# A change to a kernel

A Trainium2 kernel in raw Bass. Each change is traced through the code before it is run; then its result is given, and at the end why.

## The inputs

From the reference program:

~~~python
kernel_name = 'mk_gnn_preln_d4_gnn_r32_34ef06'
~~~

The reference program's inputs, by name, type and shape:

~~~text
x: float32 [3125, 256]
src: int32 [53125]
dst: int32 [53125]
edge_attr_4: float32 [53125, 4]
edge_attr_64: float32 [53125, 64]
L0_gnn_gamma: float32 [256]
L0_gnn_beta: float32 [256]
L0_gnn_W1: float32 [256, 256]
L0_gnn_a_src1: float32 [4, 64]
L0_gnn_a_dst1: float32 [4, 64]
L0_gnn_b1: float32 [256]
L0_gnn_W2: float32 [256, 256]
L0_gnn_a_src2: float32 [8, 32]
L0_gnn_a_dst2: float32 [8, 32]
L0_gnn_b2: float32 [256]
L0_gnn_Wu: float32 [512, 256]
L0_gnn_bu: float32 [256]
L1_gnn_mlp_w: float32 [5, 512, 256]
L1_gnn_mlp_b: float32 [5, 256]
L1_gnn_ew1: float32 [5, 1, 128]
L1_gnn_ew2: float32 [5, 3, 128]
L1_gnn_bn_g: float32 [5, 256]
L1_gnn_bn_b: float32 [5, 256]
L2_gnn_W: float32 [256, 256]
L2_gnn_b: float32 [256]
L3_gnn_W1: float32 [256, 576]
L3_gnn_b1: float32 [256]
L3_gnn_W2: float32 [256, 256]
L3_gnn_b2: float32 [256]
L3_gnn_W_ih: float32 [768, 256]
L3_gnn_b_ih: float32 [768]
L3_gnn_W_hh: float32 [768, 256]
L3_gnn_b_hh: float32 [768]
~~~

## The kernel

This version passes the check below. Parts that the changes do not touch are left out, as marked.

~~~python
from contextlib import ExitStack
import numpy as np
import concourse.bass as bass
from concourse import mybir
F32 = mybir.dt.float32
F16 = mybir.dt.float16
BF16 = mybir.dt.bfloat16
I32 = mybir.dt.int32
U32 = mybir.dt.uint32
ALU = mybir.AluOpType
ACT = mybir.ActivationFunctionType
AX = mybir.AxisListType
# ... lines 13 to 106 left out
def program(nc, a, out):
    top = ExitStack()
    with top:
# ... lines 110 to 121 left out
        def is_first(j):
            return isinstance(j, int) and j == 0
# ... lines 124 to 135 left out
        ident_bf = sb("ident_bf", [P, P], BF16)
# ... lines 137 to 162 left out
        mask = sb("mask", [P, 2, 2 * P], BF16, early)
# ... lines 164 to 188 left out
        with ExitStack() as ctx:
# ... lines 190 to 203 left out
            with nc.Block() as block:
# ... lines 205 to 225 left out
                def _(dve):
# ... lines 227 to 235 left out
                    o.did(nc.vector.tensor_scalar(ident_bf[:], iota_row[:], pidx[:, 0:1], None, ALU.is_equal))
# ... lines 237 to 257 left out
                def _(pe):
                    pe.wait_ge(hist_zero, 1)
                    pe.nop().then_inc(hots_used, 2)
                    with pe.Fori(0, HJ // HB) as b:
                        pe.wait_ge(hots_ready, b + 1)
                        for j in range(HB):
                            last = nc.tensor.matmul(
                                hist[:], lo_hot[:, bass.ds(b % 2, 1), j, :].rearrange("p o n -> p (o n)"),
                                hi_hot[:, bass.ds(b % 2, 1), j, :].rearrange("p o n -> p (o n)"),
                                start=False, stop=True, skip_group_check=True)
# ... lines 268 to 331 left out
        with ExitStack() as ctx:
# ... lines 333 to 387 left out
            with nc.Block() as block:
# ... lines 389 to 462 left out
                def _(dve):
# ... lines 464 to 512 left out
                    o.did(nc.vector.memset(mask[:, 0, P:], 1.0))
                    o.did(nc.vector.memset(mask[:, 1, 0:P], LATE))
                    o.did(TS(mask[:, 0, 0:P], lower[:], LATE - 1.0, 1.0, ALU.mult, ALU.add))
                    o.did(TS(mask[:, 1, P:], lower[:], LATE - 1.0, 1.0, ALU.mult, ALU.add))
# ... lines 517 to 544 left out
                    for c in range(PRE):
                        if c >= 4:
                            o.need(n - 3)
                        n = o.did(nc.vector.scalar_tensor_tensor(
                            pre_same[:, c % 4, :], pre_rep[:, c // 4, c % 4 // 2 * (2 * P):(c % 4 // 2 + 1) * (2 * P)], key_raw[:, c:c + 1],
                            mask[:, c % 2, :], ALU.is_equal, ALU.mult, accum_out=number_pre[:, c:c + 1]))
# ... lines 551 to 599 left out
        with ExitStack() as ctx:
# ... lines 601 to 669 left out
            with nc.Block() as block:
# ... lines 671 to 681 left out
                def _(pe):
                    def turn(t):
                        pe.wait_ge(z_ready, t + 1)
                        if t >= 2:
                            pe.wait_ge(zT_sb, t - 1)
                        for k in range(2):
                            m = nc.tensor.transpose(p_zT[t % 2][:, k, :], zs[:, t % 2, k * P:(k + 1) * P], ident[:])
                        m.then_inc(zT_ps, 1)
                    turn(0)
                    for t in range(NT):
                        if t + 1 < NT:
                            turn(t + 1)
# ... lines 694 to 733 left out
        def within(j, ahead):
            return not isinstance(j, int) or j + ahead < GROUPS
        with ExitStack() as ctx:
# ... lines 737 to 739 left out
            with ExitStack() as inner:
# ... lines 741 to 766 left out
                p_out = [ps(f"p_out{q}", [P, 2, 512], F32, inner) for q in range(2)]
                rows_in = [sem(f"a_rows_in{r}") for r in range(4)]
                rep_in = [sem(f"a_rep_in{q}") for q in range(2)]
                (idx_ready, scores_ready, turned_in, run_ready, run_turned, rhs_ready, hot_ready, away_ready, tops, fall_ready, hi_ready,
                 scale_ready, hotT_ready, tab_ready, arg_ready, weight_ready, msg_ready, sums_ready, added, place_ready,
                 keys_used, apart_ready, g_order) = (sem("a_" + x) for x in (
                     "idx_ready", "scores_ready", "turned_in", "run_ready", "run_turned", "rhs_ready", "hot_ready", "away_ready", "tops",
                     "fall_ready", "hi_ready", "scale_ready", "hotT_ready", "tab_ready", "arg_ready", "weight_ready", "msg_ready",
                     "sums_ready", "added", "place_ready", "keys_used", "apart_ready", "order"))
# ... lines 776 to 779 left out
                with nc.Block() as block:
                    @block.sync
                    def _(sp):
                        def work(g, k, i):
                            q = k % 2
                            first, n = PARTS[k]
                            if not (isinstance(g, int) and g < 2):
# ... lines 787 to 800 left out
                    def _(act):
                        def indices(g, r):
                            nc.scalar.copy(idx[r][:], src_step[:, bass.ds(g * U, U)]).then_inc(idx_ready, 1)
                        def take_scores(g, r, i):
                            act.wait_ge(rows_in[r], i * 64 + 64)
                            if not (isinstance(g, int) and g == 0):
                                act.wait_ge(turned_in, g)
                            nc.scalar.copy(scores[:].rearrange("p (u h) -> p u h", u=U), slots(r)).then_inc(scores_ready, 1)
                        def edge_hot(g, r):
                            if not (isinstance(g, int) and g < 4):
                                act.wait_ge(sums_ready, g - 3)
                            if not (isinstance(g, int) and g == 0):
# ... lines 813 to 830 left out
                        def work(j, k, i):
                            act.wait_ge(arg_ready, j + 1)
                            nc.scalar.activation(slots(k), zz[:], ACT.Exp).then_inc(weight_ready, 1)
                            if within(j, 2):
                                take_scores(j + 2, *after(k, i, 2))
                            if within(j, 1):
                                r, n = after(k, i, 1)
                                node_hot(j + 1, r % 2, n * 2 + r // 2)
                            if within(j, 2):
                                edge_hot(j + 2, (k + 2) % 4)
                            if within(j, 4):
                                indices(j + 4, k)
                            if within(j, 1):
                                rescale(j + 1, (k + 1) % 2)
                            if isinstance(j, int) and j == 3:
# ... lines 846 to 857 left out
                        rounds(act, work)
                    @block.gpsimd
                    def _(pool):
                        def gather(r, u):
                            nc.gpsimd.indirect_dma_start(
                                rows[r][:, u, :], None, att_dram,
                                bass.IndirectOffsetOnAxis(ap=idx[r][:, u:u + 1].bitcast(U32), axis=0)).then_inc(rows_in[r], 16)
                        def pair(r, n, before):
                            pool.wait_ge(placed, before * 16)
                            pool.nop().then_inc(waits_passed, 1)
                            for c in range(2):
                                nc.gpsimd.indirect_dma_start(
                                    count_dram, bass.IndirectOffsetOnAxis(ap=place[r][:, n, c:c + 1].bitcast(U32), axis=0),
                                    number[r][:, 2 * n + c:2 * n + c + 1], None, compute_op=ALU.add).then_inc(placed, 16)
                        def work(j, k, i):
                            ahead = within(j, 3)
                            r, before = (k + 3) % 4, i * BODY + PRE + PARTS[k][0]
                            pool.wait_ge(place_ready, j + 1)
                            if k % 2 == 0:
                                pair(k, 0, before)
                            if ahead:
                                pool.wait_ge(idx_ready, j + 4)
                                if not is_first(j):
                                    pool.wait_ge(sums_ready, j)
                                pool.nop().then_inc(waits_passed, 1)
                                gather(r, 0)
                                if k % 2 == 0:
                                    gather(r, 1)
                            if k % 2 == 0:
                                pair(k, 1, before + 2)
                            else:
                                pair(k, 0, before)
                                if ahead:
                                    gather(r, 1)
                            if ahead:
                                gather(r, 2)
                                gather(r, 3)
                        for g in range(3):
                            pool.wait_ge(idx_ready, g + 1)
                            for u in range(U):
                                gather(g, u)
                        rounds(pool, work)
                        pool.wait_ge(placed, CH * 16)
                        pool.wait_ge(blank_out, 16)
                    @block.tensor
                    def _(pe):
                        def turn(g):
                            pe.wait_ge(scores_ready, g + 1)
                            if not is_first(g):
                                pe.wait_ge(run_ready, g)
                            pe.nop().then_inc(waits_passed, 1)
                            nc.tensor.transpose(p_in[:], scores[:], ident[:]).then_inc(turned_in, 1)
                        def turn_back(g):
                            pe.wait_ge(run_ready, g + 1)
                            if not is_first(g):
                                pe.wait_ge(rhs_ready, g)
                            nc.tensor.matmul(p_run[:].rearrange("p u h -> p (u h)"), run[:], ident[0:U * HW, 0:U * HW],
                                             start=True, stop=True).then_inc(run_turned, 1)
                        def node_tops(g, r):
                            pe.wait_ge(rhs_ready, g + 1)
                            pe.wait_ge(hot_ready, g + 1)
                            if not is_first(g):
                                pe.wait_ge(hi_ready, g)
                            for u in range(U):
                                m = nc.tensor.matmul(p_top[:, u, :], hot[r][:, u, :], rhs[:, u, :], start=True, stop=True)
                            m.then_inc(tops, 1)
                        def look_up(g, tile):
                            pe.wait_ge(hotT_ready, g + 1)
                            pe.wait_ge(hi_ready, g + 1)
                            if not is_first(g):
                                pe.wait_ge(arg_ready, g)
                            for u in range(U):
                                m = nc.tensor.matmul(p_tab[:, u, :], hotT[:, u, :],
                                                     tab[:, bass.ds(tile, 1), :].rearrange("p o h -> p (o h)"), start=True, stop=True)
                            m.then_inc(tab_ready, 1)
                        def add_up(j, k, u):
                            q = k % 2
                            pe.wait_ge(msg_ready, j * U + u + 1)
                            for side in range(2):
                                m = nc.tensor.matmul(p_out[q][:, side, 0:HALF], hot[k][:, u, :], rows[k][:, u, side * HALF:(side + 1) * HALF],
# ... lines 938 to 954 stand in the diff
                            for k in range(4):
                                work(i * 4 + k, k, tiles)
                        turn(0)
                        turn_back(0)
                        node_tops(0, 0)
                        look_up(0, read_registers(nc, group_table, 0, 1, ET.PE, NT - 1)[0])
                        body(0, False)
                        with pe.Fori(1, GROUPS // 4 - 1) as i:
                            body(i, False)
                        body(GROUPS // 4 - 1, True)
                    @block.vector
                    def _(dve):
                        o = Order(dve, g_order)
                        TT, TS, STT = nc.vector.tensor_tensor, nc.vector.tensor_scalar, nc.vector.scalar_tensor_tensor
                        lo, hi = tab[:, :, 0:HW], tab[:, :, HW:]
                        own_slots = acc[:, :, 0:SUMS].rearrange("p t (h c) -> p t h c", h=HW)[:, :, :, HEAD - 1]
                        o.link(TT(hi, own_slots, lo, ALU.add))
                        o.did(nc.vector.memset(own_slots, 1.0))
                        o.did(nc.vector.memset(acc[:, :, SUMS:], 0.0))
                        o.link(STT(hi, hi, 0.2, hi, ALU.mult, ALU.max))
                        def flat(ap):
                            return ap.rearrange("p o s -> p (o s)")
                        def over(ap, n):
                            return ap.unsqueeze(2).broadcast_to([P, HW, n])
                        def run_up(g, q, i):
                            dve.wait_ge(rep_in[q], i * 96 + 96)
                            dve.wait_ge(turned_in, g + 1)
                            nc.vector.tensor_tensor_scan(run[:], pen[q][:], p_in[:], -BIG, ALU.add, ALU.max).then_inc(run_ready, 1)
                        def run_ends(g):
                            grp = bass.ds(g * U, U)
                            dve.wait_ge(run_turned, g + 1)
                            TS(rhs[:, :, HW], last_step[:, grp], PRESENT, None, ALU.mult)
                            TT(rhs[:, :, 0:HW], p_run[:], last_step[:, grp].unsqueeze(2).broadcast_to([P, U, HW]), ALU.mult).then_inc(rhs_ready, 1)
                        def no_edge(g):
                            dve.wait_ge(tops, g + 1)
                            return TS(absent[:], p_top[:, :, HW], -PRESENT, None, ALU.add)
                        def node_max():
                            return TT(found[:], p_top[:, :, 0:HW], absent[:].unsqueeze(2).broadcast_to([P, U, HW]), ALU.add)
                        def group_max():
                            return nc.vector.tensor_reduce(best[:], found[:].rearrange("p u h -> p h u"), AX.X, ALU.max)
                        def with_own(tile):
                            return TT(best[:], best[:], flat(tab[:, bass.ds(tile, 1), 0:HW]), ALU.add)
                        def bent():
                            return STT(best[:], best[:], 0.2, best[:], ALU.mult, ALU.max)
                        def top_of(tile):
                            return TT(best[:], best[:], flat(tab[:, bass.ds(tile, 1), HW:]), ALU.max)
                        def falls(g, q, tile):
                            TT(fall[q][:], flat(tab[:, bass.ds(tile, 1), HW:]), best[:], ALU.subtract).then_inc(fall_ready, 1)
                        def new_top(g, tile):
                            dve.wait_ge(fall_ready, g + 1)
                            TT(flat(tab[:, bass.ds(tile, 1), HW:]), best[:], best[:], ALU.max).then_inc(hi_ready, 1)
                        def alike(g, k, i, n):
                            first, count = PARTS[k]
                            if n == 0 and not (isinstance(g, int) and g < 4):
                                dve.wait_ge(placed, i * (BODY * 16) + (PRE + first + count - BODY) * 16)
                            one = STT(same[:, n, :], key_rep[k % 2][:, n // 2 * 2:n // 2 * 2 + 2, :].rearrange("p u e -> p (u e)"),
                                      column(key_raw, i * BODY + (PRE + first + n)), mask[:, n % 2, :], ALU.is_equal, ALU.mult,
                                      accum_out=number[k][:, n:n + 1])
                            if n == count - 1:
                                one.then_inc(keys_used, 1)
                        def if_first(g, k, i):
                            first, n = PARTS[k]
                            dve.wait_ge(keys_used, g + 1)
                            return STT(place_f[:, 0:n // 2, :].rearrange("p n c -> p (n c)"), number[k][:, 0:n], 0.0,
                                       key_off[:, bass.ds(i * (BODY // 2) + (PRE + first) // 2, n // 2), :].rearrange("p n c -> p (n c)"),
                                       ALU.is_gt, ALU.mult)
                        def at_place(k):
                            n = PARTS[k][1] // 2
                            TT(place[k][:, 0:n, :], place_f[:, 0:n, :], own_place[:].unsqueeze(1).broadcast_to([P, n, 2]),
                               ALU.add).then_inc(place_ready, 1)
                        def edge_places(k, i):
                            if k == 0:
                                return TS(own_tile[:], src_tile[:], column(iota_row, i), None, ALU.is_equal)
                            if k == 1:
                                return nc.vector.tensor_tensor_scan(run_place[:], own_tile[:], own_tile[:], column(offset, i), ALU.add, ALU.max)
                            if k == 2:
                                return TT(run_place[:], run_place[:], own_tile[:], ALU.mult)
                            return TT(place_sum[:], place_sum[:], run_place[:], ALU.add)
                        def weigh(j, k, u):
                            row = heads(rows[k][:, u, 0:SUMS])
                            TT(row[:, :, 0:HEAD - 1], row[:, :, 0:HEAD - 1], row[:, :, HEAD - 1:].broadcast_to([P, HW, HEAD - 1]),
                               ALU.mult).then_inc(msg_ready, 1)
                        def scale_sums(j, q, tile):
                            dve.wait_ge(sums_ready, j + 1)
                            dve.wait_ge(scale_ready, j + 1)
                            if not is_first(j):
                                dve.wait_ge(added, j)
                            own = heads(flat(acc[:, bass.ds(tile, 1), 0:SUMS]))
                            return o.did(TT(own, own, over(scale[q][:], HEAD), ALU.mult))
                        def add_sums(j, q, tile):
                            own = flat(acc[:, bass.ds(tile, 1), :]).rearrange("p (s n) -> p s n", s=2)
                            TT(own, own, p_out[q][:, :, 0:HALF], ALU.add).then_inc(added, 1)
                        def work(j, k, i, tile_before, tile_after):
                            o.enter(j)
                            q, k1, i1 = k % 2, (k + 1) % 4, i + (k + 1) // 4
                            before, ahead = not is_first(j), within(j, 1)
# ... lines 1051 to 1133 left out
                        dve.wait_ge(added, GROUPS)
# ... lines 1135 to 1551 left out
        with ExitStack() as ctx:
# ... lines 1553 to 1580 left out
            with nc.Block() as block:
# ... lines 1582 to 1590 left out
                def _(pe):
                    def turn(t):
                        if t >= 2:
                            pe.wait_ge(taken, t - 1)
                        pe.wait_ge(applied, t + 1)
                        for m in range(2):
                            k = nc.tensor.transpose(p_turn[t % 2][:, m, :], hx[:, t, m * P:(m + 1) * P], ident[:])
                        k.then_inc(turned, 1)
                    turn(0)
                    pe.wait_ge(g_in, 32)
                    for t in range(NT):
                        if t + 1 < NT:
                            turn(t + 1)
# ... lines 1604 to 1710 left out
        with ExitStack() as ctx:
# ... lines 1712 to 1718 left out
            with ExitStack() as inner:
                row_parts = sb("row_parts", [P, NT, 3, D], BF16, inner)
                attr_w = sb("attr_w", [P, D], F32, inner)
                with ExitStack() as inmost:
# ... lines 1723 to 1731 left out
                    with nc.Block() as block:
# ... lines 1733 to 1748 left out
                        def _(pe):
                            def turn(t):
                                if t >= 2:
                                    pe.wait_ge(taken, t - 1)
                                pe.wait_ge(applied, t + 1)
                                for m in range(2):
                                    k = nc.tensor.transpose(p_turn[t % 2][:, m, :], h3[:, t, m * P:(m + 1) * P], ident[:])
                                k.then_inc(turned, 1)
                            turn(0)
                            pe.wait_ge(m_in, 64)
                            for t in range(NT):
                                if t + 1 < NT:
                                    turn(t + 1)
# ... lines 1762 to 1817 left out
                (idx_ready, turn_hot_ready, sum_hot_ready, hotT_ps, attrT_ps, turned_sb, pre_done, pre_added, msg_ready, sums_ready,
                 added, local_ready) = (sem("e_" + x) for x in (
                     "idx_ready", "turn_hot_ready", "sum_hot_ready", "hotT_ps", "attrT_ps", "turned_sb", "pre_done", "pre_added", "msg_ready",
                     "sums_ready", "added", "local_ready"))
# ... lines 1822 to 1829 left out
                with nc.Block() as block:
# ... lines 1831 to 1863 left out
                    def _(pe):
                        pe.nop().then_inc(attrT_ps, 2)
                        def turn(g, q, slot, n):
                            pe.wait_ge(attrs_ready, g + 3)
                            pe.wait_ge(turned_sb, g)
                            for v in range(2):
                                r = nc.tensor.transpose(p_attrT[:, v, :], attrs[q][:, 2 * v:2 * v + 2, :].rearrange("p u c -> p (u c)"), ident[:])
                            r.then_inc(attrT_ps, 1)
                            pe.wait_ge(turn_hot_ready, g + 1)
                            for u in range(4):
                                r = nc.tensor.transpose(p_hotT[:, u, :], turn_hot[q][:, u, :], ident_bf[:])
                            r.then_inc(hotT_ps, 1)
                        def products(g, q, i, tiles):
                            pe.wait_ge(turned_sb, g + 1)
                            pe.wait_ge(pre_added, g + 1)
                            for v in range(2):
                                for half in range(2):
                                    own = slice(half * ED, (half + 1) * ED)
                                    nc.tensor.matmul(p_pre[q][:, half, v, :], attrT[q][own, v, :], attr_w[own, :],
                                                     start=(v == 0), stop=False, skip_group_check=True)
                            for u in range(4):
                                for n in range(3):
                                    r = nc.tensor.matmul(p_pre[q][:, u % 2, u // 2, :], hotT[q][:, u, :],
                                                         row_parts[:, bass.ds(tiles[u], 1), n, :].rearrange("p o d -> p (o d)"),
                                                         start=False, stop=(u >= 2 and n == 2), skip_group_check=True)
                            r.then_inc(pre_done, 1)
                        def add_up(g, q):
                            pe.wait_ge(msg_ready, g + 1)
                            pe.wait_ge(sum_hot_ready, g + 1)
                            for v in range(2):
                                pe.wait_ge(added, g * 4 + 2 * v + 2)
# ... lines 1895 to 1897 left out
                        def pair_of(i, slot, n):
                            tiles = read_registers(nc, by_src_table, i * 8 + 4, 8, ET.PE, NT - 1)
                            products(i * 2 + 1, 1, i, tiles[0:4])
                            turn(i * 2 + 2, 0, slot, n)
                            add_up(i * 2, 0)
                            products(i * 2 + 2, 0, i + 1, tiles[4:8])
                            turn(i * 2 + 3, 1, slot + 1, n)
                            add_up(i * 2 + 1, 1)
                        turn(0, 0, 0, 0)
                        products(0, 0, 0, read_registers(nc, by_src_table, 0, 4, ET.PE, NT - 1))
                        turn(1, 1, 1, 0)
# ... lines 1909 to 1913 left out
                    def _(act):
                        act.nop().then_inc(idx_ready, 2)
                        act.nop().then_inc(attrs_ready, 2)
                        def pack(g, q, slot, n):
                            act.wait_ge(group_in[slot], n * 16 + 16)
                            if not (isinstance(g, int) and g < 2):
# ... lines 1920 to 1935 left out
                        def widen_hot(g, q):
                            act.wait_ge(turn_hot_ready, g + 1)
                            if not (isinstance(g, int) and g < 2):
# ... lines 1939 to 1959 left out
                    def _(dve):
                        TT, TS = nc.vector.tensor_tensor, nc.vector.tensor_scalar
                        dve.nop().then_inc(pre_added, 2)
                        dve.nop().then_inc(added, 4)
# ... lines 1964 to 1985 left out
                        def add_sums(g, q, tiles):
                            for u in range(4):
                                if u % 2 == 0:
                                    dve.wait_ge(sums_ready, g * 2 + u // 2 + 1)
                                dve.wait_ge(added, g * 4 + u + 4)
                                own = agg_sum[:, bass.ds(tiles[u], 1), :].rearrange("p o d -> p (o d)")
                                TT(own, own, p_sum[u // 2][:, u % 2, :], ALU.add).then_inc(added, 1)
# ... lines 1993 to 2008 left out
                        dve.wait_ge(added, SL + 4)
# ... lines 2010 to 2034 left out
            with nc.Block() as block:
# ... lines 2036 to 2055 left out
                def _(pe):
                    def turn(t, q):
                        pe.wait_ge(agg_ready, t + 1)
                        for m in range(2):
                            r = nc.tensor.transpose(p_t[q][:, m, :], agg[q][:, m * P:(m + 1) * P], ident[:])
                        r.then_inc(turns, 1)
                    turn(0, 0)
                    pe.wait_ge(u_in, 80)
                    def work(t, q, i):
                        if not (isinstance(t, int) and t == NT - 1):
                            pe.wait_ge(copies, t + 1)
                            turn(t + 1, 1 - q)
# ... lines 2068 to 2082 left out
                def _(act):
# ... lines 2084 to 2090 left out
                    def work(t, q, i):
                        left = NT - t if isinstance(t, int) else NT
# ... lines 2093 to 2105 left out
                def _(dve):
# ... lines 2107 to 2112 left out
                    def work(t, q, i):
                        o.enter(t)
                        left = NT - t if isinstance(t, int) else NT
# ... lines 2116 to 2175 left out
~~~

## The check

Each version is built for the chip and then run in the instruction-level simulator with its race detector on. The run must end, and the outputs must be finite and agree with the reference within bounds. A version can fail by a data race, a semaphore race, a deadlock, NaN or inf, wrong values, a read of memory that it has not written, or a refusal by the build. The simulator fills memory that was never written with NaN and refuses most reads of bytes that still belong to an earlier tile.

## Change 1, to the kernel above

~~~diff
--- before.py
+++ after.py
@@ -938,17 +938,27 @@
                                                      start=(u == 0), stop=(u == U - 1))
                             if u == U - 1:
                                 m.then_inc(sums_ready, 1)
+                        def keep_clock(k, n, fresh=False):
+                            for i in range(n):
+                                nc.tensor.matmul(p_out[k % 2][:, i % 2, 272:], ident_bf[:], mask[:, 1, 0:240], start=fresh, stop=True,
+                                                 skip_group_check=True)
                         def work(j, k, tiles):
+                            if not (isinstance(j, int) and j < 2):
+                                pe.wait_ge(added, j - 1)
+                            keep_clock(k, 3, True)
                             if within(j, 1):
                                 turn(j + 1)
+                                keep_clock(k, 3)
                                 turn_back(j + 1)
+                                keep_clock(k, 3)
                                 node_tops(j + 1, (k + 1) % 4)
-                            if not (isinstance(j, int) and j < 2):
-                                pe.wait_ge(added, j - 1)
                             for u in range(U - 1):
+                                keep_clock(k, 3)
                                 add_up(j, k, u)
                             if within(j, 1):
+                                keep_clock(k, 3)
                                 look_up(j + 1, tiles[k])
+                            keep_clock(k, 3)
                             add_up(j, k, U - 1)
                         def body(i, last):
                             tiles = read_registers(nc, group_table, i * 4 + 1, 3 if last else 4, ET.PE, NT - 1)
~~~

### Trace

1. The diff, on the PE stream of the attention block:
- New `keep_clock(k, n, fresh)`: n matmuls into `p_out[k % 2][:, i % 2, 272:]`, stationary `ident_bf[:]`, moving `mask[:, 1, 0:240]`, `start=fresh`, no semaphore.
- `pe.wait_ge(added, j - 1)` moves from after `node_tops` to the top of `work`.
- One fresh call follows that wait. Non-fresh calls follow `turn` and `turn_back`, and precede each `add_up` and `look_up`.

2. Shapes and operands. `p_out[q]` is `[P, 2, 512]` F32, so each side is one 2 KiB bank. Columns 272 to 511 number 240, matching the moving operand. Both inputs are BF16 in SBUF and the output is fp32 within one bank, all legal for TensorE. Nothing is allocated.

3. Who writes the new reads? `ident_bf` is written by `tensor_scalar(ident_bf[:], iota_row[:], ...)` in the first block. `mask[:, 1, 0:P]` comes from `memset(..., LATE)` and `mask[:, 1, P:]` from the `TS` below it, in the second block, together covering 0:240. `mask` is still live here, since `alike` reads `mask[:, n % 2, :]` in this block. That other access is a read, so no write competes.

4. Do columns 272: overlap the sums? `add_up` writes `0:HALF` and `add_sums` reads `0:HALF`. The definition of HALF is left out. A row holds SUMS columns and the columns `SUMS:` over two halves, and the offset 272 with 240 columns left fits HALF at most 272. No printed line shows an overlap, and the only printed reader of `p_out` takes `0:HALF`.

5. Is the bank free of VectorE when the filler writes? The Trainium skill, "PSUM — Partial Sum Buffer", states that two engines on one bank and quadrant collide even on different columns, so disjoint columns settle nothing. The only printed non-PE access is `add_sums`, whose `TT(own, own, p_out[q][:, :, 0:HALF], ALU.add)` carries `then_inc(added, 1)`; after `add_sums(j)` completes, `added` = j + 1.
- j = 0, 1: q = 0, 1, no earlier reader, wait skipped.
- j = 2: waits `added >= 1`, so `add_sums(0)` on `p_out[0]` has completed.
- j = 4, first loop trip (i = 1, k = 0): waits `added >= 3`, covering `add_sums(2)`.
- Last j = GROUPS − 1, k = 3, q = 1: waits `added >= GROUPS − 2`, covering group GROUPS − 3.
Meanwhile `add_sums(j − 1)` reads the other tensor, `p_out[1 − q]`, in other banks.

6. The other direction. `add_sums(j)` follows `scale_sums`, which has `dve.wait_ge(sums_ready, j + 1)`; the increment sits on the last matmul of `add_up(j, k, U − 1)`. The last `keep_clock` of `work(j)` stands before that `add_up`. The same page states that matmuls start and complete in program order, so that increment also covers the filler. The next filler on this q is in `work(j + 2)`, behind `added >= j + 1`.

7. Written-bits in `work(j)`. The fresh call issues i = 0, 1, 2, sides 0, 1, 0, each with `start=True`: both banks have their bits cleared and columns 272: are overwritten. At j = 0 and 1 nothing unwritten is therefore accumulated onto. The following non-fresh calls add onto those columns. `add_up` at u = 0 has `start=True` per side: it clears the bank's bits and overwrites `0:HALF`. The next filler finds clear bits on 272: and overwrites, setting bits on its own columns only. For u = 1, 2, 3 the bits on `0:HALF` are still set, so the sums accumulate. No `start=True` filler falls inside the open group. The filler values are small multiples of `mask` entries and stay unread.

8. Group checks. The filler has `skip_group_check=True`. The `add_up` matmuls do not, and now see `start=False, stop=True` writes to other columns of their bank mid-group. How the check treats that is not printed; this remains an open doubt.

9. Can the earlier wait deadlock? PE at the top of `work(j)` needs `add_sums(j − 2)`. That needs `sums_ready >= j − 1`, given in PE's `work(j − 2)`, and `scale_ready >= j − 1`. VectorE's `work` takes `tile_before`, suggesting that `add_sums(j − 2)` runs in its trip j − 1; its order is left out. In that trip `k1` and `ahead` point at group j, whose `turn`, `turn_back`, `node_tops` and `look_up` PE issued in `work(j − 1)`. A cycle would need VectorE to wait on `turned_in >= j + 2` before `add_sums(j − 2)`, a two-group lead. `look_up(j + 1)` and `turn(j + 1)` share one PE trip, which indicates a one-group lead. ScalarE's `take_scores(j + 2)` waits `turned_in >= j + 2` in its trip j, after `rescale(j)` of trip j − 1, so `scale_ready >= j − 1` is already given.

10. Semaphores. No increment is added or removed. The `added` wait keeps its value, `added` has one incrementing instruction, chained by `dve.wait_ge(added, j)`, and the wait still precedes `add_up(j, k, 0)`.

11. Weighing. No printed line yields a fault. The riskiest new access is the fresh filler write into the banks that `add_sums(j − 2)` reads, closed by the moved `pe.wait_ge(added, j - 1)`. The residual risks, in order met: a group check, a deadlock through the unprinted VectorE order, an overlap if HALF exceeds 272. The forecast is a pass.

Verdict before the run: it passes the check (chance of passing: 80 in 100).

### Result

The version passed the check. It also gave the right result on a Trainium2 chip.

## Why change 1 passed

A near version read memory that it had not written, or went out of bounds:

~~~text
RuntimeError: Attempt to read data for psum tensor p_out1 (id: 21) accessed memory that's potentially conflicting with
  - turned3 (line 113, 
~~~

From that version to this one:

~~~diff
--- before.py
+++ after.py
@@ -939,13 +939,13 @@
                             if u == U - 1:
                                 m.then_inc(sums_ready, 1)
-                        def keep_clock(k, n):
+                        def keep_clock(k, n, fresh=False):
                             for i in range(n):
-                                nc.tensor.matmul(p_out[k % 2][:, i % 2, 272:], ident_bf[:], mask[:, 1, 0:240], start=False, stop=True,
+                                nc.tensor.matmul(p_out[k % 2][:, i % 2, 272:], ident_bf[:], mask[:, 1, 0:240], start=fresh, stop=True,
                                                  skip_group_check=True)
                         def work(j, k, tiles):
                             if not (isinstance(j, int) and j < 2):
                                 pe.wait_ge(added, j - 1)
+                            keep_clock(k, 3, True)
                             if within(j, 1):
-                                keep_clock(k, 3)
                                 turn(j + 1)
                                 keep_clock(k, 3)
~~~

The version holds because every filler column is first written with `start=True`. `keep_clock(k, 3, True)` issues i = 0, 1, 2 on sides 0, 1, 0, so columns `272:` of both banks of `p_out[k % 2]` are overwritten before any `start=False` filler lands there.

In the near version every filler had `start=False`. The rule comes from the Trainium skill, "PSUM — Partial Sum Buffer": such a matmul adds where the written-bit is set, and bits and data stay as earlier matmuls left them. No other printed instruction writes `272:`, so the filler read bytes that `p_out1` had never written; the message calls that memory potentially conflicting with `turned3`. It names no instruction; likely the first filler at j = 1, before that group's `start=(u == 0)` clears the bank. `p_out[0]` has the same pattern at j = 0; why it was not named is not shown. The page describes stale accumulation without an error on the chip, whereas the simulator refuses the read; no chip run of the near version is shown. The later `start=False` fillers also stand in the passing version; those before `add_up(j, k, 0)` are protected by the fresh call.

The fresh call precedes `add_up(j, k, 0)`, so it clears no open group, and follows `pe.wait_ge(added, j - 1)`, which keeps it off banks that `add_sums(j - 2)` reads.

The trace in hindsight. Step 7 decided it: the fresh call covers sides 0, 1, 0 with `start=True` before any accumulating filler, which is the line the near version lacked. Step 11 ranked the bank conflict with `add_sums` above that read of stale bytes. Step 4 inferred HALF at most 272 from the offset, step 7 took U as 4, step 8 left the group check open, and step 9 guessed the left-out VectorE order. The result settles the doubts of steps 4, 8 and 9: the check accepted the fillers, the run ended, and the values were right, also on the chip.

To carry over. When filler matmuls are added into spare columns of a PSUM bank, check that the first write to those columns in each bank has `start=True`, finds their written-bits cleared by an earlier `start=True`, or follows a memset of those columns to 0.0. Check also that a `start=True` filler falls after the wait for the bank's last reader and before the real accumulation group opens.
